# A change to a kernel

A Trainium2 kernel in Tile for eight cores. Each change is traced through the code before it is run; then its result is given, and at the end why.

## The inputs

From the reference program:

~~~python
kernel_name = 'mk_audio_tower_d1_tok_audfeat512_r4_e307fc'
~~~

The reference program's inputs, by name, type and shape, before any split over the cores:

~~~text
x: bfloat16 [128, 256, 128]
L0_tok_ln_gamma: bfloat16 [128]
L0_tok_ln_beta: bfloat16 [128]
L0_tok_W: bfloat16 [512, 128]
L0_tok_b: bfloat16 [128]
L0_attn_Wq: bfloat16 [128, 128]
L0_attn_Wk: bfloat16 [128, 128]
L0_attn_Wv: bfloat16 [128, 128]
L0_attn_Wb: bfloat16 [8, 128]
L0_attn_mixing: bfloat16 [8, 128]
L0_attn_Wd: bfloat16 [128, 128]
L0_attn_bd: bfloat16 [128]
L0_ffn_w_gating: bfloat16 [128, 6]
L0_ffn_gamma: bfloat16 [128]
L0_ffn_w1: bfloat16 [6, 128, 512]
L0_ffn_w2: bfloat16 [6, 512, 128]
~~~

## The kernel

This version passes the check below.

~~~python
import itertools
import numpy as np
import concourse.bass as bass
from concourse import mybir
FP = mybir.dt.float32
BF = mybir.dt.bfloat16
HF = mybir.dt.float16
I32 = mybir.dt.int32
ACT = mybir.ActivationFunctionType
OP = mybir.AluOpType
AX = mybir.AxisListType
P = "L0_"
NT, TG = 8, 2
G = NT // TG
TK = TG * 128
H, DH, E, HC = 8, 16, 6, 4
RK = 5.264175614742815
QD = 5
SELECT = (3,)
NEWTON1 = (1,2,3)
NEWTON = (0,1)
NEWTON2 = (1,2,3)
MD = 4
def input_shard_spec():
    return {"x": (("core_a", "core_b", "hbm"), None, None)}
def _bf(a):
    import ml_dtypes
    return np.ascontiguousarray(a).astype(ml_dtypes.bfloat16)
def _constants():
    a = np.zeros((128, 256), np.float32)
    a[:, 0:128] = np.eye(128)
    a[:, 128:256] = np.eye(128) - 1.0 / 128
    b = np.zeros((128, 256 + 16 + 512 + 12), np.float32)
    for b2 in range(2):
        for t in range(2):
            for k in range(16):
                row = b2 * 32 + t * 16 + k
                b[row, t * 128 + b2 * 64 : t * 128 + b2 * 64 + 64] = 1.0
                b[row, 256 + k] = 1.0
    for h in range(8):
        b[h, 272 + h * 64 : 272 + h * 64 + 64] = 1.0
    b[:, 784:796] = np.tile(np.arange(8, 2, -1), 2)
    return _bf(a), _bf(b)
def kernel(tc, ins, outs):
    nc = tc.nc
    x = ins["x"]
    out = outs[0]
    groups = [list(range(8))]
    ca, cb_ = _constants()
    d_a = nc.inline_tensor(ca, name="c_a")
    d_b = nc.inline_tensor(cb_, name="c_b")
    V, S, T, GP = nc.vector, nc.scalar, nc.tensor, nc.gpsimd
    with (
        tc.sbuf_pool(name="const", bufs=1) as cp,
        tc.sbuf_pool(name="work", bufs=3) as wp,
        tc.sbuf_pool(name="keep", bufs=4) as kp,
        tc.psum_pool(name="psa", bufs=1) as psa,
        tc.psum_pool(name="pss", bufs=2) as pst,
        tc.psum_pool(name="psm", bufs=2) as psm,
        tc.psum_pool(name="psc", bufs=1) as psc,
        tc.psum_pool(name="psy", bufs=2) as psy,
    ):
        with tc.block(schedule_with_timeline_sim=True):
            xs = cp.tile([128, NT, 512], BF, name="xs")
            xv = x.rearrange("b (s four) e -> (b s) (four e)", four=4).rearrange("(t p) f -> p t f", p=128)
            cA = cp.tile([128, 256], BF, name="cA")
            cB = cp.tile([128, 796], BF, name="cB")
            wtok = cp.tile([128, 4, 128], BF, name="wtok")
            wnat = cp.tile([128, 4, 128], BF, name="wnat")
            nat = cp.tile([19, 128], BF, name="nat")
            rows = cp.tile([1, 2, 128], BF, name="rows")
            wg = cp.tile([128, 6], BF, name="wg")
            w1 = cp.tile([128, E, 512], BF, name="w1")
            w2 = cp.tile([128, HC, E, 128], BF, name="w2")
            nc.scalar.dma_start(cA[:], d_a[:, :])
            nc.sync.dma_start(xs[:, 0:2, :], xv[:, 0:2, :])
            nc.scalar.dma_start(wtok[:], ins[P + "tok_W"].rearrange("(j e) d -> e j d", j=4))
            for i, (n, k) in enumerate((("tok_ln_gamma", 1), ("tok_ln_beta", 1), ("ffn_gamma", 1))):
                GP.dma_start(nat[16 + i : 17 + i, :], ins[P + n].rearrange("(o e) -> o e", o=1))
            GP.dma_start(nat[0:8, :], ins[P + "attn_mixing"][:, :])
            GP.dma_start(nat[8:16, :], ins[P + "attn_Wb"][:, :])
            nc.sync.dma_start(xs[:, 2:4, :], xv[:, 2:4, :])
            GP.dma_start(rows[:, 0, :], ins[P + "tok_b"].rearrange("(o e) -> o e", o=1))
            GP.dma_start(rows[:, 1, :], ins[P + "attn_bd"].rearrange("(o e) -> o e", o=1))
            nc.sync.dma_start(xs[:, 4:8, :], xv[:, 4:8, :])
            for i, n in enumerate(["Wq", "Wk", "Wv", "Wd"]):
                nc.sync.dma_start(wnat[:, i, :], ins[P + "attn_" + n][:, :])
            nc.sync.dma_start(cB[:], d_b[:, :])
            nc.sync.dma_start(wg[:], ins[P + "ffn_w_gating"][:, :])
            nc.sync.dma_start(w1[:], ins[P + "ffn_w1"].rearrange("e d h -> d e h"))
            for c in range(HC):
                nc.sync.dma_start(
                    w2[:, c], ins[P + "ffn_w2"].rearrange("e (c p) d -> c p e d", p=128)[c]
                )
            identb = cA[:, 0:128]
            cenb = cA[:, 128:256]
            sel = cB[:, 0:256].rearrange("p (t s) -> p t s", t=2)
            m16 = cB[0:64, 256:272]
            dh1 = cB[:, 272:784]
            tie = cB[:, 784:796].rearrange("p (t e) -> p t e", t=2)
            phases = {}
            def phase(k, inst):
                phases.setdefault(k, []).append(inst)
            LNEXP, EXP, GELU = "natural_log_exp_and_others", "exp_and_others", "gelu_and_others"
            phase(("p", 0), S.preload_act_table_set(LNEXP))
            ones = cp.tile([128, 128], BF, name="ones")
            GP.memset(ones[:], 0.0)
            GP.memset(ones[0:1, :], 1.0)
            brow = cp.tile([128, 128], HF, name="brow")
            bdrow = cp.tile([128, 128], BF, name="bdrow")
            cbTs = cp.tile([128, G, TK], BF, name="cbTs")
            nms = cp.tile([128, 2, 16, 32], BF, name="nms")
            for z_ in (brow, bdrow):
                GP.memset(z_[:], 0.0)
            V.memset(cbTs[:].rearrange("p g t -> p (g t)").bitcast(FP), 0.0)
            V.memset(nms[:].rearrange("p a c l -> p (a c l)").bitcast(FP), 0.0)
            ident = cp.tile([128, 128], HF, name="ident")
            V.tensor_copy(ident[:], identb)
            cen = cp.tile([128, 128], HF, name="cen")
            V.tensor_copy(cen[:], cenb)
            wide = cp.tile([128, 2, 192], HF, name="wide")
            GP.memset(wide[:], 0.0)
            GP.tensor_copy(wide[:, :, 64:128], identb.rearrange("p (m u) -> p u m", u=2))
            def shift(t, u):
                return wide[:, u, 64 - 64 * t : 192 - 64 * t]
            epst = cp.tile([128, 3], FP, name="epst")
            GP.memset(epst[:, 2:3], 1e-6)
            GP.memset(epst[:, 0:1], 1e-5)
            GP.memset(epst[:, 1:2], 1e-10)
            pw = psm.tile([128, 1024], BF, name="pw", tag="m")
            T.transpose(pw[:, 0:19], nat[:], identb[0:19, 0:19])
            col = cp.tile([128, 20], FP, name="col")
            V.tensor_copy(col[:, 0:19], pw[:, 0:19])
            colb = cp.tile([128, 20], BF, name="colb")
            V.tensor_copy(colb[:, 0:19], pw[:, 0:19])
            mixT, gam, fgam = col[:, 0:8], col[:, 16:17], col[:, 18:19]
            wtg = cp.tile([128, 4, 128], HF, name="wtg")
            V.tensor_scalar(wtg[:], wtok[:], gam, None, OP.mult)
            pc = psc.tile([128, 512], FP, name="pc", tag="c")
            T.matmul(pc[:], cen[:], wtg[:].rearrange("p j d -> p (j d)"), start=True, stop=True)
            wtc = cp.tile([128, 4, 128], HF, name="wtc")
            S.copy(wtc[:].rearrange("p j d -> p (j d)"), pc[:])
            pb = pst.tile([128, 512], FP, name="pb", tag="s")
            for j in range(4):
                T.matmul(pb[0:1, 0:128], colb[:, 17:18], wtok[:, j, :], start=(j == 0), stop=(j == 3))
            V.tensor_tensor(brow[0:1, :], pb[0:1, 0:128], rows[:, 0, :], OP.add)
            GP.tensor_copy(bdrow[0:1, :], rows[:, 1, :])
            def rsqrt(ve, n, tag):
                y = wp.tile([128, n], FP, name="y", tag=tag + "y")
                V.tensor_scalar(y[:].bitcast(I32), ve.bitcast(I32), -0.5, float(0x5f30ff00), OP.mult, OP.add)
                a = wp.tile([128, n], FP, name="a", tag=tag + "a")
                V.tensor_tensor(a[:], y[:], y[:], OP.mult)
                V.tensor_tensor(a[:], a[:], ve, OP.mult)
                V.scalar_tensor_tensor(a[:], a[:], -3.1411179432048533, a[:], OP.add, OP.mult)
                V.scalar_tensor_tensor(y[:], a[:], 4.4355280482823805, y[:], OP.add, OP.mult)
                return y
            wT = cp.tile([128, 4, 128], BF, name="wT")
            wc = cp.tile([128, 392], HF, name="wc")
            def prepare():
                pv = psy.tile([128, 512], BF, name="pv", tag="y")
                for i in range(4):
                    T.transpose(pv[:, i * 128 : (i + 1) * 128], wnat[:, i, :], identb)
                S.copy(wT[:].rearrange("p i d -> p (i d)"), pv[:])
                pq = psy.tile([128, 512], FP, name="pq", tag="y")
                T.matmul(pq[:, 0:384], cenb, wT[:, 0:3, :].rearrange("p i d -> p (i d)"), start=True, stop=True)
                T.matmul(pq[:, 384:392], cenb, colb[:, 8:16], start=True, stop=True)
                S.copy(wc[:], pq[:, 0:392])
                yield
            hs, xTs, atts, h2s, fTs = {}, {}, {}, {}, {}
            A, C, M, SC, Y = (psa, "a"), (psc, "c"), (psm, "m"), (pst, "s"), (psy, "y")
            STAGE1 = (A, C, Y, Y)
            SCORES = (SC, Y, SC, Y)
            STAGE4 = (C, A, SC, M)
            STAGE5 = ((Y, Y, C), (Y, Y, C), (Y, Y, C, A), (Y, Y, C, A))
            def stage1(g):
                n = TG * 4
                st = wp.tile([128, n, 6], FP, name="st")
                for t in range(TG):
                    for j in range(4):
                        V.bn_stats(st[:, t * 4 + j, :], xs[:, g * TG + t, j * 128 : (j + 1) * 128])
                q = wp.tile([128, n], FP, name="q")
                dm = wp.tile([128, n], FP, name="dm")
                V.tensor_tensor(dm[:], st[:, :, 1], st[:, :, 4], OP.subtract)
                if g not in NEWTON1:
                    V.tensor_tensor(q[:], st[:, :, 2], st[:, :, 5], OP.add)
                    V.scalar_tensor_tensor(dm[:], dm[:], 32.0, dm[:], OP.mult, OP.mult)
                    V.tensor_tensor(q[:], q[:], dm[:], OP.add)
                    r = wp.tile([128, n], FP, name="r")
                    phase(("t", g), S.activation(r[:], q[:], ACT.Ln, scale=1.0 / 128, bias=epst[:, 2:3]))
                    phase(("t", g), S.activation(r[:], r[:], ACT.Exp, scale=-0.5))
                else:
                    V.scalar_tensor_tensor(q[:], st[:, :, 2], 128 * 1e-6, st[:, :, 5], OP.add, OP.add)
                    V.scalar_tensor_tensor(dm[:], dm[:], 0.25 * RK, dm[:], OP.mult, OP.mult)
                    V.scalar_tensor_tensor(q[:], q[:], RK / 128, dm[:], OP.mult, OP.add)
                    r = rsqrt(q[:], n, "tk")
                yield
                xr = wp.tile([128, TG, 4, 128], HF, name="xr")
                for t in range(TG):
                    if g < 1 and t == 1:
                        for j in range(4):
                            V.tensor_scalar(xr[:, t, j, :], xs[:, g * TG + t, j * 128 : (j + 1) * 128],
                                            r[:, t * 4 + j : t * 4 + j + 1], None, OP.mult)
                        continue
                    GP.tensor_tensor(
                        xr[:, t], xs[:, g * TG + t, :].rearrange("p (j e) -> p j e", j=4),
                        r[:, t * 4 : t * 4 + 4].unsqueeze(2).broadcast_to([128, 4, 128]), OP.mult,
                    )
                yield
                pool, tag = STAGE1[g]
                pt = pool.tile([128, 1024], HF, name="pt", tag=tag)
                for t in range(TG):
                    for j in range(4):
                        k = t * 4 + j
                        T.transpose(pt[:, k * 128 : (k + 1) * 128], xr[:, t, j, :], ident[:])
                xnT = wp.tile([128, 1024], HF, name="xnT")
                if g < 2:
                    for t in range(TG):
                        S.copy(xnT[:, t * 512 : (t + 1) * 512], pt[:, t * 512 : (t + 1) * 512])
                else:
                    S.copy(xnT[:], pt[:])
                yield
                hps = pool.tile([128, 512], FP, name="hps", tag=tag)
                for t in range(TG):
                    ht = hps[:, t * 128 : (t + 1) * 128]
                    for j in range(4):
                        k = t * 4 + j
                        T.matmul(ht, xnT[:, k * 128 : (k + 1) * 128], wtc[:, j, :], start=(j == 0), stop=False)
                    T.matmul(ht, ones[:], brow[:], start=False, stop=True)
                h = kp.tile([128, TG, 128], HF, name="h")
                phase(("s", g), S.activation(h[:].rearrange("p t d -> p (t d)"), hps[:, 0:TK], ACT.Gelu))
                hs[g] = h
            def transposed(o, name, pool, tag):
                pt1 = pool.tile([128, 1024], HF, name="pt1", tag=tag)
                for t in range(TG):
                    T.transpose(pt1[:, t * 128 : (t + 1) * 128], o[:, t, :], ident[:])
                oT = wp.tile([128, TK], HF, name=name)
                S.copy(oT[:], pt1[:, 0:TK])
                return oT
            def aggregate(src, tag):
                st = wp.tile([128, TG, 6], FP, name="st1", tag=tag + "st")
                mv = wp.tile([128, TG, 2], FP, name="mv", tag=tag + "mv")
                for t in range(TG):
                    V.bn_stats(st[:, t, :], src[:, t, :])
                    V.bn_aggr(mv[:, t, :], st[:, t, :])
                return mv
            def stage2(g):
                h = hs[g]
                mv = aggregate(h, "l1")
                if g in NEWTON:
                    ve = wp.tile([128, TG], FP, name="ve1")
                    V.tensor_scalar(ve[:], mv[:, :, 1], RK, RK * 1e-5, OP.mult, OP.add)
                    r = rsqrt(ve[:], TG, "l1")
                else:
                    ln = wp.tile([128, TG], FP, name="ln1")
                    phase(("r", g), S.activation(ln[:], mv[:, :, 1], ACT.Ln, bias=epst[:, 0:1]))
                    r = wp.tile([128, TG], FP, name="r1")
                    phase(("r", g), S.activation(r[:], ln[:], ACT.Exp, scale=-0.5))
                o = wp.tile([128, TG, 128], HF, name="x1")
                GP.tensor_tensor(o[:], h[:], r[:].unsqueeze(2).broadcast_to([128, TG, 128]), OP.mult)
                xT = transposed(o, "xT", psa, "a")
                yield
                qkp = psa.tile([128, 512], FP, name="qkp", tag="a")
                T.matmul(qkp[:, 0:TK], wc[:, 0:128], xT[:], start=True, stop=True)
                T.matmul(qkp[:, TK : 2 * TK], wc[:, 128:256], xT[:], start=True, stop=True)
                qkT = wp.tile([128, 2, TK], BF, name="qkT")
                S.copy(qkT[:].rearrange("p a t -> p (a t)"), qkp[:])
                yield
                vps = psa.tile([128, 512], FP, name="vps", tag="a")
                for t in range(TG):
                    T.matmul(vps[:, t * 128 : (t + 1) * 128], xT[:, t * 128 : (t + 1) * 128], wc[:, 256:384],
                             start=True, stop=True)
                T.matmul(vps[0:8, TK : 2 * TK], wc[:, 384:392], xT[:], start=True, stop=True)
                yield
                vx = wp.tile([128, TG, H, DH + 1], BF, name="vx")
                GP.memset(vx[:, :, :, DH : DH + 1], 1.0)
                S.copy(vx[:, :, :, 0:DH], vps[:, 0:TK].rearrange("p (t h d) -> p t h d", t=TG, h=H))
                cbT = cbTs[:, g, :]
                S.copy(cbT[0:8, :], vps[0:8, TK : 2 * TK])
                qh = wp.tile([128, H, TK], BF, name="qh")
                GP.tensor_tensor(
                    qh[:, QD:H, :], qkT[:, 0, :].unsqueeze(1).broadcast_to([128, H - QD, TK]),
                    mixT[:, QD:H].unsqueeze(2).broadcast_to([128, H - QD, TK]), OP.mult,
                )
                for hh in range(QD):
                    V.tensor_scalar(qh[:, hh, :], qkT[:, 0, :], mixT[:, hh : hh + 1], None, OP.mult)
                atts[g] = (qkT, vx, cbT, qh)
            def stage3(g):
                qkT, vx, cbT, qh = atts[g]
                sps = []
                m1 = wp.tile([128, TG * 16], BF, name="mx1")
                for t in range(TG):
                    sp = SCORES[g][0].tile([128, 512], FP, name="sp", tag=SCORES[g][1])
                    T.matmul(sp[:], cbT[:, t * 128 : (t + 1) * 128], dh1, start=True, stop=True, skip_group_check=True)
                    for b2 in range(2):
                        c0 = t * 128 + b2 * 64
                        T.matmul(sp[b2 * 64 : b2 * 64 + 64, :], qkT[:, 1, c0 : c0 + 64], qh[:, :, c0 : c0 + 64],
                                 start=False, stop=True, skip_group_check=True)
                    V.tensor_reduce(m1[:, t * 16 : (t + 1) * 16], sp[:].rearrange("p (c l) -> p c l", l=32), AX.X, OP.max,
                                    apply_transpose=True)
                    sps.append(sp)
                yield
                mps = psm.tile([128, 1024], BF, name="mps", tag="m")
                T.transpose(mps[0:32, 0:128], m1[:], identb)
                neg = wp.tile([64, 32], BF, name="neg")
                for b2 in range(2):
                    V.tensor_reduce(
                        neg[b2 * 32 : b2 * 32 + 32, :],
                        mps[0:32, b2 * 64 : b2 * 64 + 64].rearrange("p (s l) -> p l s", s=2),
                        AX.X, OP.max, negate=True,
                    )
                nm = nms[:, g % 2]
                GP.tensor_tensor(
                    nm[0:64], m16.unsqueeze(2).broadcast_to([64, 16, 32]),
                    neg[:].unsqueeze(1).broadcast_to([64, 16, 32]), OP.mult,
                )
                yield
                cx = psm.tile([128, TG, H, DH + 1], FP, name="cx", tag="m")
                for t in range(TG):
                    sp = sps[t]
                    T.matmul(sp[:], sel[:, t, :], nm.rearrange("p c l -> p (c l)"),
                             start=False, stop=True, skip_group_check=True)
                    pT = wp.tile([128, H, 64], BF, name="pT")
                    phase(("a", g), S.activation(pT[:].rearrange("p h l -> p (h l)"), sp[:], ACT.Exp, scale=0.25))
                    for hh in range(H):
                        for b2 in range(2):
                            b = slice(b2 * 64, b2 * 64 + 64)
                            T.matmul(cx[b, t, hh, :], pT[b, hh, :], vx[b, t, hh, :], start=True, stop=True)
                yield
                rc = wp.tile([128, TG, H], FP, name="rc")
                V.reciprocal(rc[:], cx[:, :, :, DH])
                ctx = kp.tile([128, TG, 128], HF, name="ctx")
                V.tensor_tensor(
                    ctx[:].rearrange("p t (h d) -> p (t h) d", h=H),
                    cx[:].rearrange("p t h d -> p (t h) d")[:, :, 0:DH],
                    rc[:].rearrange("p t h -> p (t h)").unsqueeze(2).broadcast_to([128, TG * H, DH]), OP.mult,
                )
                h2s[g] = ctx
            def stage4(g):
                ctx, h = h2s[g], hs[g]
                pool, tag = STAGE4[g]
                cT = transposed(ctx, "cT", pool, tag)
                yield
                ops = pool.tile([128, 512], FP, name="ops", tag=tag)
                for t in range(TG):
                    ot = ops[:, t * 128 : (t + 1) * 128]
                    T.matmul(ot, ident[:], h[:, t, :], start=True, stop=False)
                    T.matmul(ot, cT[:, t * 128 : (t + 1) * 128], wT[:, 3, :], start=False, stop=False)
                    T.matmul(ot, ones[:], bdrow[:], start=False, stop=True)
                h2 = ops[:, 0:TK].rearrange("p (t d) -> p t d", t=TG)
                mv = aggregate(h2, "l2")
                h2h = wp.tile([128, TG, 128], HF, name="h2h")
                S.copy(h2h[:], h2)
                if g in NEWTON2:
                    ve = wp.tile([128, 2, TG], FP, name="ve2")
                    V.tensor_scalar(ve[:, 0, :], mv[:, :, 1], RK * (1.0 + 1e-5), RK * 1e-10, OP.mult, OP.add)
                    V.tensor_scalar(ve[:, 1, :], mv[:, :, 1], RK, RK * 1e-5, OP.mult, OP.add)
                    rr = rsqrt(ve[:].rearrange("p a t -> p (a t)"), 2 * TG, "l2")
                else:
                    ln = wp.tile([128, 2, TG], FP, name="ln2")
                    phase(("g", g), S.activation(ln[:, 0, :], mv[:, :, 1], ACT.Ln, scale=1.0 + 1e-5, bias=epst[:, 1:2]))
                    rr = wp.tile([128, TG], FP, name="rr")
                    phase(("g", g), S.activation(rr[:], ln[:, 0, :], ACT.Exp, scale=-0.5))
                    phase(("g", g), S.activation(ln[:, 1, :], mv[:, :, 1], ACT.Ln, bias=epst[:, 0:1]))
                o = wp.tile([128, TG, 128], HF, name="x2")
                V.tensor_scalar(o[:, 0, :], h2[:, 0, :], mv[:, 0, 0:1], rr[:, 0:1], OP.subtract, OP.mult)
                nb = wp.tile([128, 1], FP, name="nb")
                V.scalar_tensor_tensor(nb[:], mv[:, 1, 0:1], -1.0, rr[:, 1:2], OP.mult, OP.mult)
                S.activation(o[:, 1, :], h2[:, 1, :], ACT.Identity, scale=rr[:, 1:2], bias=nb[:])
                yield
                pt2 = pool.tile([128, 1024], HF, name="pt2", tag=tag)
                for t in range(TG):
                    T.transpose(pt2[:, t * 128 : (t + 1) * 128], o[:, t, :], ident[:])
                pq2 = pt2[:, 0:TK].rearrange("p (q u) -> p u q", u=2)
                fT = wp.tile([128, TK], HF, name="fT")
                S.copy(fT[:].rearrange("p (u q) -> p u q", u=2), pq2)
                fg = wp.tile([128, TK], HF, name="fg")
                S.activation(fg[:].rearrange("p (u q) -> p u q", u=2), pq2, ACT.Copy, scale=fgam)
                rt = wp.tile([128, TG], FP, name="rt")
                rth = wp.tile([128, TG], HF, name="rth")
                if g in NEWTON2:
                    V.scalar_tensor_tensor(rt[:], ve[:, 0, :], 1.0 / RK, rr[:, 0:TG], OP.mult, OP.mult)
                    V.tensor_tensor(rth[:], rt[:], rr[:, TG : 2 * TG], OP.mult)
                else:
                    V.tensor_tensor(rt[:], ln[:, 0, :], ln[:, 1, :], OP.subtract)
                    phase(("g", g), S.activation(rth[:], rt[:], ACT.Exp, scale=0.5))
                yield
                lps = pool.tile([128, 512], FP, name="lps", tag=tag)
                for u in range(2):
                    T.matmul(lps[:, u * 6 : u * 6 + 6], fT[:, u * 128 : (u + 1) * 128], wg[:], start=True, stop=True)
                for u in range(2):
                    for t in range(TG):
                        T.matmul(lps[:, 16 + u : 17 + u], shift(t, u), rth[:, t : t + 1], start=(t == 0), stop=(t == TG - 1))
                lv = lps[:, 0 : TG * 6].rearrange("p (t e) -> p t e", t=TG)
                def bc(a):
                    return a.unsqueeze(2).broadcast_to([128, TG, 6])
                l1 = wp.tile([128, TG], FP, name="gl1")
                V.tensor_reduce(l1[:], lv, AX.X, OP.max)
                mk = wp.tile([128, TG, 6], FP, name="mk")
                for t in range(TG):
                    V.scalar_tensor_tensor(mk[:, t, :], lv[:, t, :], l1[:, t : t + 1], tie[:, t, :], OP.is_ge, OP.mult)
                kx = wp.tile([128, TG], BF, name="kx")
                V.tensor_reduce(kx[:], mk[:], AX.X, OP.max)
                yield
                kps = pool.tile([128, 512], FP, name="kps", tag=tag)
                for t in range(TG):
                    T.matmul(kps[:, t * 128 : (t + 1) * 128], kx[:, t : t + 1].broadcast_to([128, 128]), identb,
                             start=True, stop=True)
                for u in range(2) if g in SELECT else ():
                    for t in range(TG):
                        T.matmul(kps[:, TK + u * 128 : TK + u * 128 + 128], shift(t, u), h2h[:, t, :],
                                 start=(t == 0), stop=(t == TG - 1))
                kb = wp.tile([128, TK], HF, name="kb")
                S.copy(kb[:], kps[:, 0:TK])
                if g in SELECT:
                    res = kp.tile([128, TK], FP, name="res")
                    S.copy(res[:], kps[:, TK : 2 * TK])
                mb = wp.tile([128, E, TK], HF, name="mb")
                xm = wp.tile([128, E, TK], HF, name="xm")
                for e in reversed(range(E)):
                    V.tensor_scalar(mb[:, e, :], kb[:], float(8 - e), None, OP.is_equal)
                for eng, e0, e1 in ((GP, MD, E), (V, 0, MD)):
                    eng.tensor_tensor(
                        xm[:, e0:e1, :], mb[:, e0:e1, :], fg[:].unsqueeze(1).broadcast_to([128, e1 - e0, TK]), OP.mult
                    )
                yield
                lg = wp.tile([128, TG, 6], FP, name="lg")
                V.tensor_tensor(lg[:], lv, bc(l1[:]), OP.subtract)
                V.tensor_tensor(lg[:], lg[:], bc(lps[:, 16:18]), OP.mult)
                eg = wp.tile([128, TG, 6], FP, name="eg")
                phase(("e", g), S.activation(lg[:], lg[:], ACT.Tanh, scale=0.5))
                V.tensor_scalar(eg[:], lg[:], -1.0, 1.0, OP.mult, OP.add)
                V.reciprocal(eg[:], eg[:])
                V.tensor_tensor(mk[:], tie, bc(kx[:]), OP.is_equal)
                z = wp.tile([128, TG], FP, name="z")
                V.tensor_reduce(z[:], eg[:], AX.X, OP.add)
                V.scalar_tensor_tensor(eg[:], mk[:], 0.5, eg[:], OP.is_lt, OP.mult)
                s2 = wp.tile([128, TG], FP, name="s2")
                V.tensor_reduce(s2[:], eg[:], AX.X, OP.max)
                V.tensor_scalar(z[:], z[:], 2e-9, -6e-9, OP.mult, OP.add)
                V.scalar_tensor_tensor(z[:], s2[:], 2.0, z[:], OP.mult, OP.add)
                gt = wp.tile([128, TG], FP, name="gt")
                V.reciprocal(gt[:], z[:])
                cg = wp.tile([128, TG, 6], FP, name="cg")
                GP.tensor_tensor(cg[:], mk[:], bc(gt[:]), OP.mult)
                if g in SELECT:
                    fTs[g] = (xm, cg, res)
                    return
                dg = wp.tile([128, TG, E, 128], HF, name="dg")
                for t in range(TG):
                    GP.tensor_tensor(
                        dg[:, t], ident[:].unsqueeze(1).broadcast_to([128, E, 128]),
                        cg[:, t, :].unsqueeze(2).broadcast_to([128, E, 128]), OP.mult,
                    )
                fTs[g] = (xm, dg, h2h)
            def stage5(g):
                xm, cg, res = fTs[g]
                banks = itertools.cycle(STAGE5[g])
                def bank(name, n):
                    pool, tag = next(banks)
                    return pool.tile([128, n], FP, name=name, tag=tag)
                hid = wp.tile([128, HC, TK], BF, name="hid")
                for c2 in range(HC // 2):
                    ph = bank("ph", 512)
                    for ci in range(2):
                        c = c2 * 2 + ci
                        for e in range(E):
                            T.matmul(ph[:, ci * TK : (ci + 1) * TK], w1[:, e, c * 128 : (c + 1) * 128], xm[:, e, :],
                                     start=(e == 0), stop=(e == E - 1))
                    yield
                    phase(("f", g), S.activation(hid[:, c2 * 2 : c2 * 2 + 2, :].rearrange("p c t -> p (c t)"), ph[:], ACT.Gelu))
                ob = wp.tile([128, 2, 128], BF, name="ob")
                acc = wp.tile([128, 2, 128], FP, name="acc")
                ysb = wp.tile([128, TG, E, 128], HF, name="ysb")
                for u in range(2):
                    yps = [bank("yp", 384) for _ in range(2)]
                    for c in range(HC):
                        for eh in range(2):
                            T.matmul(yps[eh][:], hid[:, c, u * 128 : (u + 1) * 128],
                                     w2[:, c, eh * 3 : eh * 3 + 3, :].rearrange("p e d -> p (e d)"),
                                     start=(c == 0), stop=(c == HC - 1))
                        if c % 2:
                            yield
                    if g not in SELECT:
                        for eh in range(2):
                            S.copy(ysb[:, u, eh * 3 : eh * 3 + 3, :].rearrange("p e d -> p (e d)"), yps[eh][:])
                        continue
                    for e in range(E):
                        V.scalar_tensor_tensor(
                            (ob if e == E - 1 else acc)[:, u, :], yps[e // 3][:, e % 3 * 128 : e % 3 * 128 + 128],
                            cg[:, u, e : e + 1],
                            res[:, u * 128 : u * 128 + 128] if e == 0 else acc[:, u, :], OP.mult, OP.add,
                        )
                    yield
                if g not in SELECT:
                    fin = bank("fin", 512)
                    for u in range(2):
                        dst = fin[:, u * 128 : u * 128 + 128]
                        for t in range(TG):
                            T.matmul(dst, shift(t, u), res[:, t, :], start=(t == 0), stop=False)
                        for e in range(E):
                            T.matmul(dst, cg[:, u, e, :], ysb[:, u, e, :], start=False, stop=(e == E - 1))
                    S.copy(ob[:].rearrange("p u d -> p (u d)"), fin[:, 0:256])
                every = wp.tile([128, 8, TK], BF, name="every")
                with tc.collective(replica_groups=groups, shared_outs=[every[:]], sems=1) as cc:
                    (recv,) = cc.sems
                    cc.remote_dma_broadcast_einops(
                        every[:], ob[:].rearrange("p u d -> p (u d)"), remote_sem=recv, repeat="R p f -> S p R f"
                    )
                    cc.wait_inc(recv, 16, acquire=[every[:]])
                ov = out.rearrange("b s d -> (b s) d").rearrange("(r g p u) d -> g p r (u d)", r=8, g=G, u=2)[g]
                nc.sync.dma_start(ov, every[:])
            def chain(*gens):
                for x_ in gens:
                    yield from x_
            def pre(k, table):
                phase(("p", k), S.preload_act_table_set(table))
                yield
            def weave(*gens):
                live = list(gens)
                while live:
                    for x_ in list(live):
                        try:
                            next(x_)
                        except StopIteration:
                            live.remove(x_)
            def run(*gens):
                for x_ in gens:
                    for _ in x_:
                        pass
            run(stage1(0), pre(1, GELU), prepare(), stage1(1), stage2(0), stage3(0))
            run(stage2(1), stage1(2), stage4(0), stage1(3), pre(2, LNEXP), stage3(1), stage2(2))
            run(stage3(2), stage2(3), stage3(3), stage4(1), stage4(2), stage4(3))
            run(pre(3, GELU), stage5(0), stage5(1), stage5(2), stage5(3))
            order = [
                ["p0", "t0"],
                ["p1", "s0", "s1", "s2", "s3"],
                ["p2", "a0", "a1", "a2", "a3", "r2", "r3", "g0"],
                ["p3", "e0", "e1", "f0", "e2", "f1", "e3", "f2", "f3"],
            ]
            info = mybir.DependencyInfo(mybir.DependencyClass.NoSync, mybir.DependencyReason.DATA)
            prev = []
            for names in order:
                steps = [[n] for n in names if n[0] == "p"] + [[n for n in names if n[0] != "p"]]
                for step in steps:
                    cur = [i_ for n in step for i_ in phases[(n[0], int(n[1:]))]]
                    for c in cur:
                        for p_ in prev:
                            tc.add_manual_dep(c.ins, p_.ins.name, info, reason="table")
                    prev = cur
~~~

## The check

Each version is built for the chip and then run in the instruction-level simulator with its race detector on. The run must end, and the outputs must be finite and agree with the reference within bounds. A version can fail by a data race, a semaphore race, a deadlock, NaN or inf, wrong values, a read of memory that it has not written, or a refusal by the build. The simulator fills memory that was never written with NaN and refuses most reads of bytes that still belong to an earlier tile. Tile gives a tile its slot at its first write; tiles of one tag take their slots in the order in which the code first writes them, while other ready work may be reordered; a deadlock over slots is found when the kernel is built.

## Change 1, to the kernel above

~~~diff
--- before.py
+++ after.py
@@ -18,8 +18,8 @@
 QD = 5
 SELECT = (3,)
 NEWTON1 = (1,2,3)
-NEWTON = (0,1)
-NEWTON2 = (1,2,3)
+NEWTON = (0,1,2,3)
+NEWTON2 = (0,1,2,3)
 MD = 4
 def input_shard_spec():
     return {"x": (("core_a", "core_b", "hbm"), None, None)}
@@ -230,7 +230,7 @@
                 phase(("s", g), S.activation(h[:].rearrange("p t d -> p (t d)"), hps[:, 0:TK], ACT.Gelu))
                 hs[g] = h
             def transposed(o, name, pool, tag):
-                pt1 = pool.tile([128, 1024], HF, name="pt1", tag=tag)
+                pt1 = pool.tile([128, 512], HF, name="pt1", tag=tag)
                 for t in range(TG):
                     T.transpose(pt1[:, t * 128 : (t + 1) * 128], o[:, t, :], ident[:])
                 oT = wp.tile([128, TK], HF, name=name)
@@ -299,7 +299,7 @@
                                     apply_transpose=True)
                     sps.append(sp)
                 yield
-                mps = psm.tile([128, 1024], BF, name="mps", tag="m")
+                mps = psm.tile([128, 512], BF, name="mps", tag="m")
                 T.transpose(mps[0:32, 0:128], m1[:], identb)
                 neg = wp.tile([64, 32], BF, name="neg")
                 for b2 in range(2):
@@ -340,7 +340,7 @@
                 pool, tag = STAGE4[g]
                 cT = transposed(ctx, "cT", pool, tag)
                 yield
-                ops = pool.tile([128, 512], FP, name="ops", tag=tag)
+                ops = pool.tile([128, 256], FP, name="ops", tag=tag)
                 for t in range(TG):
                     ot = ops[:, t * 128 : (t + 1) * 128]
                     T.matmul(ot, ident[:], h[:, t, :], start=True, stop=False)
@@ -367,7 +367,7 @@
                 V.scalar_tensor_tensor(nb[:], mv[:, 1, 0:1], -1.0, rr[:, 1:2], OP.mult, OP.mult)
                 S.activation(o[:, 1, :], h2[:, 1, :], ACT.Identity, scale=rr[:, 1:2], bias=nb[:])
                 yield
-                pt2 = pool.tile([128, 1024], HF, name="pt2", tag=tag)
+                pt2 = pool.tile([128, 512], HF, name="pt2", tag=tag)
                 for t in range(TG):
                     T.transpose(pt2[:, t * 128 : (t + 1) * 128], o[:, t, :], ident[:])
                 pq2 = pt2[:, 0:TK].rearrange("p (q u) -> p u q", u=2)
@@ -384,7 +384,7 @@
                     V.tensor_tensor(rt[:], ln[:, 0, :], ln[:, 1, :], OP.subtract)
                     phase(("g", g), S.activation(rth[:], rt[:], ACT.Exp, scale=0.5))
                 yield
-                lps = pool.tile([128, 512], FP, name="lps", tag=tag)
+                lps = pool.tile([128, 384], FP, name="lps", tag=tag)
                 for u in range(2):
                     T.matmul(lps[:, u * 6 : u * 6 + 6], fT[:, u * 128 : (u + 1) * 128], wg[:], start=True, stop=True)
                 for u in range(2):
@@ -401,19 +401,20 @@
                 kx = wp.tile([128, TG], BF, name="kx")
                 V.tensor_reduce(kx[:], mk[:], AX.X, OP.max)
                 yield
-                kps = pool.tile([128, 512], FP, name="kps", tag=tag)
+                kps = lps[:, 128:384]
                 for t in range(TG):
                     T.matmul(kps[:, t * 128 : (t + 1) * 128], kx[:, t : t + 1].broadcast_to([128, 128]), identb,
                              start=True, stop=True)
-                for u in range(2) if g in SELECT else ():
-                    for t in range(TG):
-                        T.matmul(kps[:, TK + u * 128 : TK + u * 128 + 128], shift(t, u), h2h[:, t, :],
-                                 start=(t == 0), stop=(t == TG - 1))
                 kb = wp.tile([128, TK], HF, name="kb")
                 S.copy(kb[:], kps[:, 0:TK])
                 if g in SELECT:
                     res = kp.tile([128, TK], FP, name="res")
-                    S.copy(res[:], kps[:, TK : 2 * TK])
+                    rps = pool.tile([128, 256], FP, name="rps", tag=tag)
+                    for u in range(2):
+                        for t in range(TG):
+                            T.matmul(rps[:, u * 128 : u * 128 + 128], shift(t, u), h2h[:, t, :],
+                                     start=(t == 0), stop=(t == TG - 1))
+                    S.copy(res[:], rps[:])
                 mb = wp.tile([128, E, TK], HF, name="mb")
                 xm = wp.tile([128, E, TK], HF, name="xm")
                 for e in reversed(range(E)):
@@ -528,14 +529,14 @@
                     for _ in x_:
                         pass
             run(stage1(0), pre(1, GELU), prepare(), stage1(1), stage2(0), stage3(0))
-            run(stage2(1), stage1(2), stage4(0), stage1(3), pre(2, LNEXP), stage3(1), stage2(2))
-            run(stage3(2), stage2(3), stage3(3), stage4(1), stage4(2), stage4(3))
+            run(stage1(2), stage2(1), stage1(3), pre(2, EXP), stage3(1), stage2(2))
+            run(stage4(0), stage3(2), stage2(3), stage3(3), stage4(1), stage4(2), stage4(3))
             run(pre(3, GELU), stage5(0), stage5(1), stage5(2), stage5(3))
             order = [
                 ["p0", "t0"],
                 ["p1", "s0", "s1", "s2", "s3"],
-                ["p2", "a0", "a1", "a2", "a3", "r2", "r3", "g0"],
-                ["p3", "e0", "e1", "f0", "e2", "f1", "e3", "f2", "f3"],
+                ["p2", "a0", "a1", "a2", "a3"],
+                ["p3", "f0", "f1", "f2", "f3"],
             ]
             info = mybir.DependencyInfo(mybir.DependencyClass.NoSync, mybir.DependencyReason.DATA)
             prev = []
~~~

### Trace

Step 1. The hunks in order.
- `NEWTON` and `NEWTON2` now hold all four groups, so stage2(2), stage2(3) and stage4(0) take the `rsqrt` branch.
- `pt1` narrows to 512 HF, `mps` to 512 BF, `ops` to 256 FP, `pt2` to 512 HF and `lps` to 384 FP; the tags stay.
- `kps` becomes the view `lps[:, 128:384]` instead of its own tile.
- The `res` matmuls move into a new tile `rps` [128,256] FP on the same tag, for g=3 only.
- The run lists are reordered: stage1(2) precedes stage2(1), stage4(0) moves to the third list, and pre(2) loads EXP.
- `order` drops r2, r3, g0 and e0..e3.

Step 2. The narrowed tiles.
- `transposed` writes and reads `pt1[:, 0:256]`, under 512.
- `mps` is touched at `[0:32, 0:128]`.
- `ops` is written at t*128 for t=0,1, so 0:256, and read as `ops[:, 0:TK]` with TK=256.
- `pt2` is used at 0:256.
- All fit, and every tag still pads to one 2 KiB bank. The transposes keep their dtypes: HF out of HF, and BF for `mps`.

Step 3. The `lps` view. `lps` is 384*4 = 1536 bytes, one bank. The logits sit at 0:12, the two scale columns at 16:18, and `kps` at 128:384. `kps[:, t*128 : (t+1)*128]` for t=0,1 maps to 128:256 and 256:384. No columns overlap, and nothing reads past 384. `S.copy(kb[:], kps[:, 0:TK])` reads exactly the 256 columns written.

Step 4. Can the new `start=True` in that bank spoil an open group? The open group is `lps[:, 16 + u : 17 + u]` with `start=(t == 0)`, where t=1 must accumulate. The Trainium skill's PSUM page says that the start clears the written-bits of the whole bank, not its data. A `kps` matmul between t=0 and t=1 would therefore turn an add into an overwrite.

The `kps` operand is `kx`, which follows `mk`, which follows `l1`, and `l1` is a VectorE read of `lv` in this tile. That read is traced after all four `shift` matmuls, and a VectorE access is serialized after TensorE accesses in the same bank of one tile. So `kx` cannot exist until the t=1 matmuls are done. The group is closed by then, and the cleared bits leave 0:18 as data.

Between the two `kps` matmuls, t=1's start clears t=0's bits, but each is a single complete product. This closes.

Step 5. Is there a bank collision on that shared bank? The traced accessors are TensorE `lps`, VectorE `l1` and `mk`, TensorE `kps`, ScalarE `kb`, then VectorE `lg` reading `lv` and `lps[:, 16:18]`. All belong to one tile, and same-bank pairs on different engines are ordered within a tile. `lg` therefore waits for the `kb` copy and reads intact data. It needs nothing downstream of itself, so no cycle appears. The earlier separate `kps` tile needed `lps` released on a one-slot tag for g=0 and g=1; that wait has gone.

Step 6. `rps` for g=3. STAGE4[3] is M, which has two slots. Before it come cT's `pt1`, `ops`, `pt2` and `lps`. At the first write of `rps`, `lps` may hold one slot. `pt2` has its last readers in `fT` and `fg`, both needed before `lps`'s logits or independent of `rps`; its slot frees. Stage5 uses only Y, C and A, so no later M tile competes. Four matmuls write 0:256 with t=0 start and t=1 stop per u, and the `u` groups run one after another. `S.copy(res[:], rps[:])` reads all 256 columns, all written. `h2h` is written earlier in the same stage.

Step 7. Newton for the new groups. In stage4(0), `ve` is [128,2,2] and `rr` is [128,4]. `rr[:, 0:1]` and `rr[:, 1:2]` are the two tokens' first factors, and `rr[:, TG : 2 * TG]` the second factors. `rt` and `rth` take the matching branch under the same test, so `ln` is never named. `ve` is in scope, since both uses are guarded by `NEWTON2`. The RK scaling is the one in use for the other groups, and the formula does not depend on g. In stage2(2) and stage2(3), `r` is [128,2], the shape the broadcast expects. Values stay equivalent within the polynomial's error.

Step 8. Tables and phases. `phases[("r",2)]` and `phases[("g",0)]` are no longer created, and `order` no longer asks for them, so there is no KeyError. The Tanh instructions in ("e", g) are now unordered by hand. Do they meet a wrong table? Tanh of group g needs stage3(g)'s Exp through `ctx`, so it follows p2. The skill's ScalarE page lists tanh in `exp_and_others` and says that a compiler pass puts a load before any activation that needs one. After p3, a Tanh under the GELU set is covered by that same pass at worst, at a cost in time. Exp in a0..a3 lies in the EXP set. The Ln in stage1(0) keeps p0's LNEXP. No correctness fault follows.

Step 9. The reordering and slots. a0 of stage3(0), traced in the first list, waits for p2, which waits for s0..s3. Do s2 and s3 need anything held by stage3(0)?
- Stage1(2) and stage1(3) use Y. Its earlier tiles are `pv` and `pq`, both released by copies in `prepare`. Stage3(1)'s two `sp` tiles on Y come after stage1(3) in the text, so they cannot block it.
- Stage2(1) uses A, after stage2(0), with no Exp in between.
- Stage3(0) holds both SC slots and one M slot. The next SC tiles are stage3(2)'s, after a0.
- C: stage1(1), then stage4(0), then stage5; stage4(0)'s move changes no C order.
- A: stage2(1), (2), (3), then stage4(1), then stage5(2) and stage5(3).

No cycle is found among banks.

Step 10. SBUF slots, three per work tag. `qkT`, `vx` and `qh` for g=0,1,2 fill three, and g=3 waits on stage3(0), which is traced earlier and needs only stage1. `h2h` and `xm` for g=3 wait on stage5(0). That needs f0, p3 and a0..a3, none depending on stage4(3), and its banks Y and C are free by then. With e3 no longer tied to phase p3, there are fewer edges, not more. `h` and `ctx` have four slots. Deleted tags only shrink space.

Step 11. Weighing. The riskiest new access is the `kps` matmul with `start=True` in the bank that still holds `lv` and `lps[:, 16:18]`. It is closed by `V.tensor_reduce(l1[:], lv, AX.X, OP.max)`, through which `kx` follows the finished groups. The remaining doubts are a slot order inside the scheduler and Newton accuracy for group 0's gating; neither shows a failing line. The forecast is a pass.

Verdict before the run: it passes the check (chance of passing: 85 in 100).

### Result

The version passed the check.

## Why change 1 passed

A near version deadlocked:

~~~text
concourse.bass_interp.DeadlockException: Deadlock detected!
Tile ph_1187 (needed by I-1188, InstMatmult from kernel.py::467) is waiting for a slot of tag 'y' of pool 'psy' (bufs=2); all of that tag's slots are held by sp_838, sp_843.
If the tiles on a line above must be live at the same time, raise bufs= for their tag or give some of them another tag.
Core 0, ins I-836, InstLoadActFuncSet from kernel.py::516 deadlocked waiting for instruction I-1200, InstActivation from kernel.py::470 to start in instruction I-836
Core 0, ins I-836, InstLoadActFuncSet from kernel.py::516 deadlocked waiting for instruction I-1214, InstActivation from kernel.py::470 to start in instruction I-836
[cut]
~~~

From that version to this one (the hunks that bear on the fault; 7 others are left out):

~~~diff
--- before.py
+++ after.py
@@ -529,14 +530,12 @@
                         pass
             run(stage1(0), pre(1, GELU), prepare(), stage1(1), stage2(0), stage3(0))
-            run(stage2(1), stage1(2), stage4(0), stage1(3), pre(2, LNEXP), stage3(1), stage2(2))
-            run(stage3(2), stage2(3), pre(3, GELU), pre(4, LNEXP), stage3(3), stage4(1), stage4(2), stage4(3))
-            run(stage5(0), pre(5, GELU), stage5(1), stage5(2), stage5(3))
+            run(stage1(2), stage2(1), stage1(3), pre(2, EXP), stage3(1), stage2(2))
+            run(stage4(0), stage3(2), stage2(3), stage3(3), stage4(1), stage4(2), stage4(3))
+            run(pre(3, GELU), stage5(0), stage5(1), stage5(2), stage5(3))
             order = [
                 ["p0", "t0"],
                 ["p1", "s0", "s1", "s2", "s3"],
-                ["p2", "a0", "a1", "r2", "r3", "g0", "a2"],
-                ["p3", "e0", "f0"],
-                ["p4", "a3", "g1"],
-                ["p5", "e1", "e2", "f1", "e3", "f2", "f3"],
+                ["p2", "a0", "a1", "a2", "a3"],
+                ["p3", "f0", "f1", "f2", "f3"],
             ]
             info = mybir.DependencyInfo(mybir.DependencyClass.NoSync, mybir.DependencyReason.DATA)
~~~

The near version broke on tag `y`, which has two slots. Stage3(3) takes both for its `sp` tiles, because `SCORES` gives group 3 `Y`. They are released only after the a3 Exp. Stage5(0) then wants the tag for `ph`, as `STAGE5[0]` starts `(Y, Y, C)`. By the check's rule, tiles of one tag are first written in code order, so `ph` must follow these `sp` tiles.

The near version ordered `["p3", "e0", "f0"]` before `["p4", "a3", "g1"]`. Its message shows `ph_1187` waiting on `sp_838` and `sp_843`, and the table load I-836 waiting on the activations I-1200 and I-1214. I-836 is p4: it is a table load from `pre`, numbered just before those `sp` tiles as `pre(4, LNEXP)` stands just before `stage3(3)`, and of the two loads written there only p4 was ordered after f0. I-1200 and I-1214, numbered soon after `ph_1187`, are the f0 Gelus. The cycle is then: p4 waits for f0, f0 needs `ph`, `ph` needs a slot held by `sp`, and `sp` needs a3, which waits for p4.

This version has `["p2", "a0", "a1", "a2", "a3"]` before `["p3", "f0", "f1", "f2", "f3"]`. So a3 waits for no Gelu of stage5, and the slots come free without waiting for anything that needs `ph`. The rule comes from the code's manual edges, the stated tag order and the message.

The new `start=True` in the bank of `lps` is safe because `kx` comes from `l1`, read after the group has closed.

On a chip. No chip run of this version is shown, and a pass in the simulator leaves that open.

The trace in hindsight. The forecast was right. Step 10 decided it, in one sentence: stage5(0) "needs f0, p3 and a0..a3, none depending on stage4(3)", with `Y` and `C` free by then. That is the a-before-f order on which the result turns. Step 9 listed the orders of C and A but not the sequence on Y from stage3(3) to stage5(0), so the two-slot wait was closed without being walked. Step 4 rightly closed the written-bits risk. One clause of step 10 is too narrow: stage3(0) does not need "only stage1", since it also reads stage2(0)'s tiles through `atts[0]`; stage2(0) is traced before it, so nothing turns on this. Step 8 relied partly on a compiler pass that places table loads, which the skill page supports. The pass settles, for the simulator, the two doubts left in step 11: slot order and the Newton accuracy for group 0.

To carry over. When activation phases are reordered by manual edges, check for each PSUM tag that the phase releasing its earlier tiles is not placed after a phase that needs a later tile of the same tag.
